# Two-layer recurrence: exact three-way bf16 split of the recurrent products, doubled layer-1 state kept beside its activations, reordered per-step work

A Trainium2 kernel in raw Bass, reviewed for correctness before it was run.

## The reference

~~~python
import numpy as np
import jax
import jax.numpy as jnp
def _softmax(x, axis=-1):
    return jax.nn.softmax(x, axis=axis)
def _gelu(x):
    return jax.nn.gelu(x, approximate=True)
def _silu(x):
    return jax.nn.silu(x)
def _sigmoid(x):
    return jax.nn.sigmoid(x)
def _layernorm(x, axis=-1, eps=1e-05):
    m = jnp.mean(x, axis=axis, keepdims=True)
    v = jnp.var(x, axis=axis, keepdims=True)
    return (x - m) / jnp.sqrt(v + eps)
def _scatter_add(tgt, idx, src, axis=0):
    return tgt.at[idx].add(src)
def _segment_sum(src, seg, n):
    return jax.ops.segment_sum(src, seg, n)
kernel_name = 'mk_cond_resid_d2_seqx_r8_c2f0b0'
def setup_inputs(seed: int=0):
    np.random.seed(seed)
    _w = jnp.asarray
    def _rec_inputs():
        import jax
        import jax.numpy as jnp
        _rk = jax.random.key(seed)
        x = -0.000125 + 0.9999 * jax.random.normal(jax.random.fold_in(_rk, 1), (32, 128, 128), jnp.float32)
        _lenS = 128 - jax.random.randint(jax.random.fold_in(_rk, 7), (32,), 0, max(1, 128 // 4) + 1, jnp.int32)
        _lenS2 = 128 - jax.random.randint(jax.random.fold_in(_rk, 8), (32,), 0, max(1, 128 // 4) + 1, jnp.int32)
        cond_1024 = -0.00493535 + 1.00056 * jax.random.normal(jax.random.fold_in(_rk, 11), (32, 128), jnp.float32)
        return (x, cond_1024)
    x, cond_1024 = _rec_inputs()
    def _L0_cond_setup():
        import jax, jax.numpy as jnp
        import numpy as np
        import math
        N, T, D, H = (64, 64, 128, 128)
        key = jax.random.key(seed)
        k1, k2, k3, k4 = jax.random.split(key, 4)
        x = jax.random.normal(k1, (N, T, D), dtype=jnp.float32)
        h0 = jax.random.normal(k2, (N, H), dtype=jnp.float32)
        Wx = jax.random.normal(k3, (D, 4 * H), dtype=jnp.float32) / math.sqrt(D)
        Wh = jax.random.normal(k4, (H, 4 * H), dtype=jnp.float32) / math.sqrt(H)
        b = jnp.zeros((4 * H,), dtype=jnp.float32)
        return {'x': x, 'h0': h0, 'Wx': Wx, 'Wh': Wh, 'b': b}
    _L0_cond_all = _L0_cond_setup()
    _L0_cond_in = {k: v for k, v in _L0_cond_all.items() if k in ('Wx', 'Wh', 'b')}
    del _L0_cond_all
    def _L1_cond_setup():
        import jax, jax.numpy as jnp
        from jax import lax
        import numpy as np
        B, T, U = (64, 64, 128)
        key = jax.random.key(seed)
        k1, k2, k3 = jax.random.split(key, 3)
        x = jax.random.normal(k1, (B, T, U), dtype=jnp.float32)
        h0 = jax.random.normal(k2, (B, U), dtype=jnp.float32)
        limit = float(np.sqrt(6.0 / (2 * U + 2 * U)))
        weight = jax.random.uniform(k3, (2 * U, 2 * U), minval=-limit, maxval=limit, dtype=jnp.float32)
        bias = jnp.zeros((2 * U,), dtype=jnp.float32)
        return {'x': x, 'h0': h0, 'weight': weight, 'bias': bias}
    _L1_cond_all = _L1_cond_setup()
    _L1_cond_in = {k: v for k, v in _L1_cond_all.items() if k in ('weight', 'bias')}
    del _L1_cond_all
    return {'x': x, 'cond_1024': cond_1024, 'L0_cond_Wx': _L0_cond_in['Wx'], 'L0_cond_Wh': _L0_cond_in['Wh'], 'L0_cond_b': _L0_cond_in['b'], 'L1_cond_weight': _L1_cond_in['weight'], 'L1_cond_bias': _L1_cond_in['bias']}
def reference(x, cond_1024, L0_cond_Wx, L0_cond_Wh, L0_cond_b, L1_cond_weight, L1_cond_bias):
    import jax
    import jax.numpy as jnp
    def _L0_cond_ref(x, h0, Wx, Wh, b):
        import jax, jax.numpy as jnp
        import numpy as np
        import math
        N, T, D, H = (64, 64, 128, 128)
        Hdim = h0.shape[1]
        xW = jnp.einsum('ntd,dg->ntg', x, Wx) + b
        def step(carry, xw_t):
            prev_h, prev_c = carry
            a = xw_t + prev_h @ Wh
            i = jax.nn.sigmoid(a[:, :Hdim])
            f = jax.nn.sigmoid(a[:, Hdim:2 * Hdim])
            o = jax.nn.sigmoid(a[:, 2 * Hdim:3 * Hdim])
            g = jnp.tanh(a[:, 3 * Hdim:])
            next_c = f * prev_c + i * g
            next_h = o * jnp.tanh(next_c)
            return ((next_h, next_c), next_h)
        c0 = jnp.zeros_like(h0)
        _, hs = jax.lax.scan(step, (h0, c0), jnp.swapaxes(xW, 0, 1))
        return jnp.swapaxes(hs, 0, 1)
    def _L1_cond_ref(x, h0, weight, bias):
        import jax, jax.numpy as jnp
        from jax import lax
        import numpy as np
        B, T, U = (64, 64, 128)
        units = h0.shape[-1]
        def step(h, xt):
            cell_inputs = jnp.concatenate([xt, h], axis=-1)
            m = cell_inputs @ weight + bias
            g_act = m[:, :units]
            c_act = m[:, units:]
            c = jnp.tanh(c_act)
            g = jax.nn.sigmoid(g_act + 1.0)
            h_new = g * h + (1.0 - g) * c
            return (h_new, h_new)
        xs = jnp.swapaxes(x, 0, 1)
        _, ys = lax.scan(step, h0, xs)
        return jnp.swapaxes(ys, 0, 1)
    x = x + _L0_cond_ref(x, cond_1024, L0_cond_Wx, L0_cond_Wh, L0_cond_b)
    x = x + _L1_cond_ref(x, cond_1024, L1_cond_weight, L1_cond_bias)
    return x
_drawn_inputs = setup_inputs
def setup_inputs(seed=0):
    import zlib
    import numpy as np
    out = dict(_drawn_inputs(seed))
    spreads = {'L0_cond_b': (0.0, 0.1), 'L1_cond_bias': (0.0, 0.1)}
    factors = {}
    for name, (base, spread) in spreads.items():
        noise = np.random.default_rng([zlib.crc32(name.encode()), seed]).standard_normal(out[name].shape)
        drawn = base * np.exp(spread * noise) if base else spread * noise
        out[name] = jnp.asarray(drawn.astype(out[name].dtype))
    for name, factor in factors.items():
        out[name] = (out[name] * factor).astype(out[name].dtype)
    return out
~~~

## The kernel before

This version passed the check below.

~~~python
import concourse.bass as bass
from concourse import mybir
from contextlib import ExitStack
F32 = mybir.dt.float32
BF16 = mybir.dt.bfloat16
ALU = mybir.AluOpType
ACT = mybir.ActivationFunctionType
P = 128
N = 32
T = 128
GS = 4
GROUPS = T // GS
BODY = 2 * GS
LAG = GS
GATES = ("o", "i", "f", "g")
SOURCE = {"i": 0, "f": 1, "o": 2, "g": 3}
NG = len(GATES)
def two_layer_recurrence(nc, x, h_first, wx, wh, b0, w1, b1, out):
    x_g = x.rearrange("n (g t) d -> g t n d", t=GS)
    out_g = out.rearrange("n (g t) d -> g t n d", t=GS)
    ctx = ExitStack()
    with ctx:
        def sb(name, shape, dt=F32):
            return ctx.enter_context(nc.sbuf_tensor(name, shape, dt))
        def bank(name):
            return ctx.enter_context(nc.psum_tensor(name, [P, 512], F32))
        def sem(name):
            return ctx.enter_context(nc.semaphore(name))
        x_rows = sb("x_rows", [P, 2, P])
        cond_rows = sb("cond_rows", [N, P])
        wx_raw = sb("wx_raw", [P, NG * P])
        wh_raw = sb("wh_raw", [P, NG * P])
        w1_raw = sb("w1_raw", [P, 2, 2 * P])
        bias_rows = sb("bias_rows", [P, P])
        wx_s = sb("wx_s", [P, NG, P])
        wh_s = sb("wh_s", [P, NG, P])
        w1_s = sb("w1_s", [P, 2, 2, P])
        rest_mid = sb("rest_mid", [P, P])
        rest_low = sb("rest_low", [P, P])
        part = sb("part", [P, 3, P], BF16)
        bias_lhs = sb("bias_lhs", [P, P], BF16)
        pick_sum = sb("pick_sum", [P, 6])
        pick = sb("pick", [P, 6], BF16)
        ident = sb("ident", [P, P])
        xT = sb("xT", [P, 2, GS, N])
        x1T = sb("x1T", [P, 2, GS, N])
        hT = sb("hT", [P, BODY, N])
        uT = sb("uT", [P, BODY, N])
        sumT = sb("sumT", [P, GS, N])
        acts = sb("acts", [P, 2, (NG + 1) * N])
        pair = sb("pair", [P, 2 * N])
        tanh_c = sb("tanh_c", [P, 2, N])
        acts1 = sb("acts1", [P, 2, 2 * N])
        diff = sb("diff", [P, N])
        gated = sb("gated", [P, N])
        out_rows = sb("out_rows", [P, 2, P])
        a0 = [bank(f"a0_{i}") for i in range(2)]
        ao = [bank(f"ao_{i}") for i in range(2)]
        a1 = [bank(f"a1_{i}") for i in range(2)]
        xT_ps = bank("xT_ps")
        out_ps = bank("out_ps")
        x_in = [sem(f"x_in{i}") for i in range(2)]
        cond_in = sem("cond_in")
        wx_in, wh_in, w1_in, b_in = sem("wx_in"), sem("wh_in"), sem("w1_in"), sem("b_in")
        out_stored = [sem(f"out_stored{i}") for i in range(2)]
        ident_zero, ident_ready = sem("ident_zero"), sem("ident_ready")
        rows_zero = sem("rows_zero")
        wx_ready, wh_ready, w1_ready = sem("wx_ready"), sem("wh_ready"), sem("w1_ready")
        bias_step, bias_ready = sem("bias_step"), sem("bias_ready")
        cond_turned = sem("cond_turned")
        ifg_summed, o_summed = sem("ifg_summed"), sem("o_summed")
        ifg_ready, o_ready = sem("ifg_ready"), sem("o_ready")
        pair_ready, cell_ready, tanh_c_ready = sem("pair_ready"), sem("cell_ready"), sem("tanh_c_ready")
        h_ready = sem("h_ready")
        a1_summed, acts1_ready = sem("a1_summed"), sem("acts1_ready")
        diff_ready, gated_ready = sem("diff_ready"), sem("gated_ready")
        u_ready = sem("u_ready")
        x_turned, xT_ready, x1_ready = sem("x_turned"), sem("xT_ready"), sem("x1_ready")
        sum_ready, out_turned, out_ready = sem("sum_ready"), sem("out_turned"), sem("out_ready")
        block = ctx.enter_context(nc.Block())
        def a0_group(c):
            return a0[c][:, 0:GS * 3 * N].rearrange("p (t g n) -> p t g n", t=GS, g=3)
        def ao_group(c):
            return ao[c][:, 0:GS * N].rearrange("p (t n) -> p t n", t=GS)
        def a0_step(j):
            o = (j % GS) * 3 * N
            return a0[j // GS % 2][:, o:o + 3 * N]
        def ao_step(j):
            o = (j % GS) * N
            return ao[j // GS % 2][:, o:o + N]
        def a1_step(j):
            o = (j % GS) * 2 * N
            return a1[j // GS % 2][:, o:o + 2 * N]
        def schedule(eng, body):
            body(0, True, False)
            with eng.Fori(BODY, T - BODY, BODY) as s0:
                body(s0, False, False)
            body(T - BODY, False, True)
        @block.gpsimd
        def _(pool):
            nc.gpsimd.memset(bias_rows[:, :], 0.0).then_inc(ident_zero, 1)
            nc.gpsimd.memset(ident[:, :], 0.0).then_inc(ident_zero, 1)
            pool.wait_ge(ident_zero, 2)
            nc.gpsimd.affine_select(out=ident[:, :], in_=ident[:, :], compare_op=ALU.not_equal, fill=1.0,
                                    base=0, pattern=[[-1, P]], channel_multiplier=1).then_inc(ident_ready, 1)
            nc.gpsimd.affine_select(out=bias_rows[:, :], in_=bias_rows[:, :], compare_op=ALU.not_equal,
                                    fill=1.0, base=-6, pattern=[[0, P]],
                                    channel_multiplier=1).then_inc(rows_zero, 1)
        @block.sync
        def _(sp):
            def load_x(g, slot):
                for t in range(GS):
                    sp.dma_start(x_rows[t * N:(t + 1) * N, slot, :], x_g[g, t]).then_inc(x_in[slot], 16)
            def store_out(g, slot):
                for t in range(GS):
                    sp.dma_start(out_g[g, t], out_rows[t * N:(t + 1) * N, slot, :]).then_inc(out_stored[slot], 16)
            load_x(0, 0)
            sp.dma_start(wx_raw[:, :], wx).then_inc(wx_in, 16)
            sp.dma_start(w1_raw[:, :, :], w1.rearrange("(h k) n -> k h n", h=2)).then_inc(w1_in, 16)
            load_x(1, 1)
            sp.wait_ge(x_turned, GS)
            load_x(2, 0)
            def body(s0, first, last):
                g0 = s0 // GS if isinstance(s0, int) else s0 // GS
                for c in range(2):
                    s = s0 + c * GS
                    if not (last):
                        sp.wait_ge(x_turned, s + 2 * GS)
                        load_x(g0 + c + 3, (c + 1) % 2) if not (last) else None
                    if not first:
                        sp.wait_ge(out_ready, s - GS)
                        store_out(g0 + c - 2, c)
            body(0, True, False)
            with sp.Fori(BODY, T - 2 * BODY, BODY) as s0:
                body(s0, False, False)
            for s in range(T - 2 * BODY, T, GS):
                g = s // GS
                if g + 3 < GROUPS:
                    sp.wait_ge(x_turned, s + 2 * GS)
                    load_x(g + 3, (g + 1) % 2)
                sp.wait_ge(out_ready, s - GS)
                store_out(g - 2, g % 2)
            for g in range(GROUPS, GROUPS + 2):
                sp.wait_ge(out_ready, GS * (g - 1))
                store_out(g - 2, g % 2)
            for c in range(2):
                sp.wait_ge(out_stored[c], 16 * GS * GROUPS // 2)
        @block.tensor
        def _(pe):
            def turn_x(slot):
                nc.tensor.transpose(xT_ps[:, 0:P], x_rows[:, slot, :], ident[:, :]).then_inc(x_turned, GS)
            def bias0(c):
                nc.tensor.matmul(a0_group(c), bias_lhs[:, :],
                                 pick[:, 1:NG].unsqueeze(1).unsqueeze(3).to_broadcast([P, GS, 3, N]),
                                 start=True, stop=False, skip_group_check=True)
                nc.tensor.matmul(ao_group(c), bias_lhs[:, :],
                                 pick[:, 0:1].unsqueeze(1).to_broadcast([P, GS, N]),
                                 start=True, stop=False, skip_group_check=True)
            def project0(c, q):
                nc.tensor.matmul(a0_group(c)[:, :, q - 1, :] if q else ao_group(c),
                                 wx_s[:, q, :], xT[:, c, :, :], start=False, stop=False, skip_group_check=True)
            def bias1(c):
                nc.tensor.matmul(a1[c][:, 0:GS * 2 * N].rearrange("p (t g n) -> p t g n", t=GS, g=2),
                                 bias_lhs[:, :],
                                 pick[:, NG:NG + 2].unsqueeze(1).unsqueeze(3).to_broadcast([P, GS, 2, N]),
                                 start=True, stop=False, skip_group_check=True)
            def project1(c, q):
                nc.tensor.matmul(a1[c][:, 0:GS * 2 * N].rearrange("p (t g n) -> p t g n", t=GS, g=2)[:, :, q, :],
                                 w1_s[:, 0, q, :], x1T[:, c, :, :], start=False, stop=False,
                                 skip_group_check=True)
            def layer0(s, j):
                pe.wait_ge(h_ready, s + 1)
                for q in (1, 2, 3, 0):
                    mm = nc.tensor.matmul(a0_step(j)[:, (q - 1) * N:q * N] if q else ao_step(j), wh_s[:, q, :],
                                          hT[:, (j - 1) % BODY, :], start=False, stop=True,
                                          skip_group_check=True)
                    if q == 3:
                        mm.then_inc(ifg_summed, 1)
                mm.then_inc(o_summed, 1)
            def layer1(r, j):
                pe.wait_ge(u_ready, r + 1)
                for q in range(2):
                    mm = nc.tensor.matmul(a1_step(j)[:, q * N:(q + 1) * N], w1_s[:, 1, q, :],
                                          uT[:, (j - 1) % BODY, :], start=False, stop=True,
                                          skip_group_check=True)
                mm.then_inc(a1_summed, 1)
            def start_layer1_group(r, c):
                pe.wait_ge(x1_ready, r + GS)
                bias1(c)
                project1(c, 0)
                project1(c, 1)
            pe.wait_ge(ident_ready, 1)
            pe.wait_ge(cond_in, 16)
            nc.tensor.transpose(out_ps[:, 0:N], cond_rows[:, :], ident[0:N, 0:N]).then_inc(cond_turned, 1)
            pe.wait_ge(x_in[0], 16 * GS)
            turn_x(0)
            pe.wait_ge(bias_ready, 1)
            bias0(0)
            pe.wait_ge(wx_ready, 1)
            pe.wait_ge(xT_ready, GS)
            for q in range(NG):
                project0(0, q)
            pe.wait_ge(wh_ready, 1)
            def body(s0, first, last):
                for j in range(BODY):
                    s, c, k = s0 + j, j // GS, j % GS
                    other = (c + 1) % 2
                    more = not (last and c == 1)
                    layer0(s, j)
                    if k == 0 and more:
                        pe.wait_ge(x_in[other], 16 * GS // BODY * (s0 + (1 if c else 0) * BODY + BODY) if c else
                                   16 * GS // BODY * (s0 + BODY))
                        turn_x(other)
                    if k == 0 and not (first and c == 0):
                        if first:
                            pe.wait_ge(w1_ready, 1)
                        start_layer1_group(s - LAG, other)
                    if not (first and c == 0):
                        layer1(s - LAG, (j - LAG) % BODY)
                    if k == 1 and more:
                        bias0(other)
                        pe.wait_ge(xT_ready, s - 1 + 2 * GS)
                        project0(other, 0)
                        project0(other, 1)
                    if k == 2:
                        if not first:
                            pe.wait_ge(sum_ready, s - 2 - GS)
                            nc.tensor.transpose(out_ps[:, 0:P], sumT[:, :, :].rearrange("p t n -> p (t n)"),
                                                ident[:, :]).then_inc(out_turned, GS)
                        if more:
                            project0(other, 2)
                    if k == 3 and more:
                        project0(other, 3)
            schedule(pe, body)
            start_layer1_group(T - LAG, 1)
            for k in range(GS):
                layer1(T - LAG + k, GS + k)
            for g in range(GROUPS, GROUPS + 2):
                pe.wait_ge(sum_ready, GS * (g - 1))
                if g > GROUPS:
                    pe.wait_ge(out_ready, GS * (g - 2))
                nc.tensor.transpose(out_ps[:, 0:P], sumT[:, :, :].rearrange("p t n -> p (t n)"),
                                    ident[:, :]).then_inc(out_turned, GS)
        @block.scalar
        def _(act):
            def copy_xT(c, count):
                act.wait_ge(x_turned, count)
                nc.scalar.activation(xT[:, c, :, :].rearrange("p t n -> p (t n)"), xT_ps[:, 0:P],
                                     ACT.Copy).then_inc(xT_ready, GS)
            def copy_out(c, count, stored):
                act.wait_ge(out_turned, count)
                if stored is not None:
                    act.wait_ge(out_stored[c], stored)
                nc.scalar.activation(out_rows[:, c, :], out_ps[:, 0:P], ACT.Copy).then_inc(out_ready, GS)
            def layer0(s, j):
                act.wait_ge(ifg_summed, s + 1)
                nc.scalar.activation(acts[:, j % 2, N:NG * N], a0_step(j),
                                     ACT.Tanh).then_inc(ifg_ready, 1)
                act.wait_ge(o_summed, s + 1)
                nc.scalar.activation(acts[:, j % 2, 0:N], ao_step(j), ACT.Tanh).then_inc(o_ready, 1)
                act.wait_ge(cell_ready, s + 1)
                nc.scalar.activation(tanh_c[:, j % 2, :], acts[:, (j + 1) % 2, NG * N:(NG + 1) * N], ACT.Tanh,
                                     scale=0.5).then_inc(tanh_c_ready, 1)
            def layer1(r, j):
                act.wait_ge(a1_summed, r + 1)
                nc.scalar.activation(acts1[:, j % 2, :], a1_step(j), ACT.Tanh).then_inc(acts1_ready, 1)
            act.dma_start(cond_rows[:, :], h_first).then_inc(cond_in, 16)
            act.dma_start(wh_raw[:, :], wh).then_inc(wh_in, 16)
            act.wait_ge(rows_zero, 1)
            b0_v = b0.rearrange("(g n) -> g n", n=P)
            b1_v = b1.rearrange("(g n) -> g n", n=P)
            for q in range(3):
                r = 32 * q
                act.dma_start(bias_rows[r:r + 1, :], b0_v[2:3, :]).then_inc(b_in, 16)
                act.dma_start(bias_rows[r + 1:r + 3, :], b0_v[0:2, :]).then_inc(b_in, 16)
                act.dma_start(bias_rows[r + 3:r + 4, :], b0_v[3:4, :]).then_inc(b_in, 16)
                act.dma_start(bias_rows[r + 4:r + 6, :], b1_v[:, :]).then_inc(b_in, 16)
            copy_xT(0, GS)
            def body(s0, first, last):
                for j in range(BODY):
                    s, c, k = s0 + j, j // GS, j % GS
                    layer0(s, j)
                    if not (first and c == 0):
                        layer1(s - LAG, (j - LAG) % BODY)
                    if k == 0 and not (last and c == 1):
                        copy_xT((c + 1) % 2, s + 2 * GS)
                    if k == 3 and not first:
                        copy_out(c, s - 3 - GS, 16 * GS // BODY * (s0 - BODY))
            body(0, True, False)
            body1 = lambda: None
            for j in range(BODY):
                s, c, k = BODY + j, j // GS, j % GS
                layer0(s, j)
                layer1(s - LAG, (j - LAG) % BODY)
                if k == 0:
                    copy_xT((c + 1) % 2, s + 2 * GS)
                if k == 3:
                    copy_out(c, s - 3 - GS, None)
            with act.Fori(2 * BODY, T - BODY, BODY) as s0:
                body(s0, False, False)
            body(T - BODY, False, True)
            for k in range(GS):
                layer1(T - LAG + k, GS + k)
            for g in range(GROUPS, GROUPS + 2):
                copy_out(g % 2, GS * (g - 1), 16 * GS * (g // 2 - 1))
        @block.vector
        def _(dve):
            steps = [0]
            def then(ins):
                steps[0] += 1
                ins.then_inc(bias_step, 1)
                dve.wait_ge(bias_step, steps[0])
            def layer0(s, j):
                b, nxt = j % 2, (j + 1) % 2
                dve.wait_ge(ifg_ready, s + 1)
                nc.vector.scalar_tensor_tensor(out=pair[:, :], in0=acts[:, b, N:3 * N], scalar=1.0,
                                               in1=acts[:, b, 3 * N:5 * N], op0=ALU.add,
                                               op1=ALU.mult).then_inc(pair_ready, 1)
                dve.wait_ge(pair_ready, s + 1)
                nc.vector.scalar_tensor_tensor(out=acts[:, nxt, NG * N:(NG + 1) * N], in0=pair[:, N:2 * N],
                                               scalar=0.5, in1=pair[:, 0:N], op0=ALU.mult,
                                               op1=ALU.add).then_inc(cell_ready, 1)
                dve.wait_ge(o_ready, s + 1)
                dve.wait_ge(tanh_c_ready, s + 1)
                nc.vector.scalar_tensor_tensor(out=hT[:, j, :], in0=acts[:, b, 0:N], scalar=1.0,
                                               in1=tanh_c[:, b, :], op0=ALU.add,
                                               op1=ALU.mult).then_inc(h_ready, 1)
            def layer1(r, j):
                b = j % 2
                dve.wait_ge(acts1_ready, r + 1)
                nc.vector.tensor_tensor(diff[:, :], uT[:, (j - 1) % BODY, :], acts1[:, b, N:2 * N],
                                        ALU.subtract).then_inc(diff_ready, 1)
                dve.wait_ge(diff_ready, r + 1)
                nc.vector.scalar_tensor_tensor(out=gated[:, :], in0=acts1[:, b, 0:N], scalar=1.0,
                                               in1=diff[:, :], op0=ALU.add, op1=ALU.mult).then_inc(gated_ready, 1)
                dve.wait_ge(gated_ready, r + 1)
                nc.vector.scalar_tensor_tensor(out=uT[:, j, :], in0=gated[:, :], scalar=0.5,
                                               in1=acts1[:, b, N:2 * N], op0=ALU.mult,
                                               op1=ALU.add).then_inc(u_ready, 1)
            def add_layer0(c, count):
                dve.wait_ge(h_ready, count + 1)
                nc.vector.scalar_tensor_tensor(out=x1T[:, c, :, :].rearrange("p t n -> p (t n)"),
                                               in0=hT[:, c * GS:(c + 1) * GS, :].rearrange("p t n -> p (t n)"),
                                               scalar=0.5, in1=xT[:, c, :, :].rearrange("p t n -> p (t n)"),
                                               op0=ALU.mult, op1=ALU.add).then_inc(x1_ready, GS)
            def add_layer1(c, count):
                dve.wait_ge(u_ready, count + 1)
                nc.vector.tensor_tensor(sumT[:, :, :].rearrange("p t n -> p (t n)"),
                                        uT[:, c * GS:(c + 1) * GS, :].rearrange("p t n -> p (t n)"),
                                        x1T[:, c, :, :].rearrange("p t n -> p (t n)"),
                                        ALU.add).then_inc(sum_ready, GS)
            nc.vector.memset(acts[:, 0, NG * N:(NG + 1) * N], 0.0)
            dve.wait_ge(rows_zero, 1)
            dve.wait_ge(b_in, 16 * 12)
            then(nc.vector.tensor_copy(part[:, 0, :], bias_rows[:, :]))
            then(nc.vector.tensor_tensor(rest_mid[:, :], bias_rows[:, :], part[:, 0, :], ALU.subtract))
            then(nc.vector.tensor_copy(part[:, 1, :], rest_mid[:, :]))
            then(nc.vector.tensor_tensor(rest_low[:, :], rest_mid[:, :], part[:, 1, :], ALU.subtract))
            then(nc.vector.tensor_copy(part[:, 2, :], rest_low[:, :]))
            then(nc.vector.memset(bias_lhs[:, :], 0.0))
            for q in range(3):
                r = 32 * q
                then(nc.vector.tensor_copy(bias_lhs[r:r + 32, :], part[r:r + 32, q, :]))
            dve.wait_ge(ident_ready, 1)
            then(nc.vector.tensor_tensor(pick_sum[:, :], ident[:, 0:6], ident[:, 32:38], ALU.add))
            then(nc.vector.tensor_tensor(pick_sum[:, :], pick_sum[:, :], ident[:, 64:70], ALU.add))
            then(nc.vector.tensor_tensor(pick_sum[:, 4:5], pick_sum[:, 4:5], ident[:, 6:7], ALU.add))
            then(nc.vector.tensor_copy(pick[:, :], pick_sum[:, :]))
            then(nc.vector.tensor_scalar(pick[:, 0:3], pick_sum[:, 0:3], 0.5, None, ALU.mult))
            nc.vector.tensor_scalar(pick[:, 4:5], pick_sum[:, 4:5], 0.5, None, ALU.mult).then_inc(bias_ready, 1)
            dve.wait_ge(cond_turned, 1)
            nc.vector.tensor_scalar(hT[:, BODY - 1, :], out_ps[:, 0:N], 2.0, None, ALU.mult).then_inc(h_ready, 1)
            nc.vector.tensor_copy(uT[:, BODY - 1, :], out_ps[:, 0:N]).then_inc(u_ready, 1)
            dve.wait_ge(wx_in, 16)
            for q, name in enumerate(GATES):
                src = SOURCE[name] * P
                ins = nc.vector.tensor_scalar(wx_s[:, q, :], wx_raw[:, src:src + P],
                                              1.0 if name == "g" else 0.5, None, ALU.mult)
            ins.then_inc(wx_ready, 1)
            dve.wait_ge(wh_in, 16)
            for q, name in enumerate(GATES):
                src = SOURCE[name] * P
                ins = nc.vector.tensor_scalar(wh_s[:, q, :], wh_raw[:, src:src + P],
                                              0.5 if name == "g" else 0.25, None, ALU.mult)
            ins.then_inc(wh_ready, 1)
            dve.wait_ge(w1_in, 16)
            nc.vector.tensor_scalar(w1_s[:, :, 0, :], w1_raw[:, :, 0:P], 0.5, None, ALU.mult)
            nc.vector.tensor_copy(w1_s[:, :, 1, :], w1_raw[:, :, P:2 * P]).then_inc(w1_ready, 1)
            def body(s0, first, last):
                for j in range(BODY):
                    s, c, k = s0 + j, j // GS, j % GS
                    layer0(s, j)
                    if not (first and c == 0):
                        layer1(s - LAG, (j - LAG) % BODY)
                    if k == 0 and not first:
                        add_layer1(c, s - GS)
                    if k == 3:
                        dve.wait_ge(xT_ready, s + 1)
                        add_layer0(c, s + 1)
            schedule(dve, body)
            for k in range(GS):
                layer1(T - LAG + k, GS + k)
                if k == 0:
                    add_layer1(0, T - GS)
            dve.wait_ge(out_turned, T - GS)
            add_layer1(1, T)
_INS = ["x", "cond_1024", "L0_cond_Wx", "L0_cond_Wh", "L0_cond_b", "L1_cond_weight", "L1_cond_bias"]
def kernel(**inputs):
    import numpy as _np
    import concourse.bacc as _bacc
    from concourse import mybir as _mybir
    from concourse.bass_utils import run_bass_kernel_spmd as _run
    nc = _bacc.Bacc("TRN2", target_bir_lowering=False, num_devices=1)
    arrays, args = {}, []
    for name in _INS:
        a = _np.ascontiguousarray(inputs[name])
        arrays[f"in_{name}_dram"] = a
        args.append(nc.dram_tensor(f"in_{name}_dram", a.shape, _mybir.dt.from_np(a.dtype), kind="ExternalInput").ap())
    shape = inputs["x"].shape
    out = nc.dram_tensor("out_0_dram", shape, F32, kind="ExternalOutput").ap()
    two_layer_recurrence(nc, *args, out)
    r = _run(nc, [arrays], core_ids=[0])
    return r.results[0]["out_0_dram"]
~~~

## The change

The recurrent matmuls of both layers move from fp32 to bf16. Weights are split once into three bf16 parts. Each new state is split into its upper bf16 half, the upper half of the remainder and an exact low part, and six products per gate recover fp32 accuracy. Layer 1 keeps twice its state in `acts1` beside tanh(g), tanh(-g) and tanh(c), so two vector instructions replace three in its update. Projections, sums and low-part splits are placed in the waiting gaps of the recurrent chain.

~~~diff
--- before.py
+++ after.py
@@ -32,10 +32,15 @@
         wh_raw = sb("wh_raw", [P, NG * P])
         w1_raw = sb("w1_raw", [P, 2, 2 * P])
         bias_rows = sb("bias_rows", [P, P])
         wx_s = sb("wx_s", [P, NG, P])
-        wh_s = sb("wh_s", [P, NG, P])
-        w1_s = sb("w1_s", [P, 2, 2, P])
+        w1x_s = sb("w1x_s", [P, 2, P])
+        wh_s = sb("wh_s", [P, NG * P])
+        wh_rest = sb("wh_rest", [P, 2, NG * P])
+        wh_part = sb("wh_part", [P, 3, NG * P], BF16)
+        w1h_s = sb("w1h_s", [P, 2 * P])
+        w1h_rest = sb("w1h_rest", [P, 2, 2 * P])
+        w1h_part = sb("w1h_part", [P, 3, 2 * P], BF16)
         rest_mid = sb("rest_mid", [P, P])
         rest_low = sb("rest_low", [P, P])
         part = sb("part", [P, 3, P], BF16)
         bias_lhs = sb("bias_lhs", [P, P], BF16)
@@ -44,16 +49,18 @@
         ident = sb("ident", [P, P])
         xT = sb("xT", [P, 2, GS, N])
         x1T = sb("x1T", [P, 2, GS, N])
         hT = sb("hT", [P, BODY, N])
-        uT = sb("uT", [P, BODY, N])
+        h_rest = sb("h_rest", [P, 2, N])
+        h_low = sb("h_low", [P, 2, N], BF16)
         sumT = sb("sumT", [P, GS, N])
         acts = sb("acts", [P, 2, (NG + 1) * N])
         pair = sb("pair", [P, 2 * N])
         tanh_c = sb("tanh_c", [P, 2, N])
-        acts1 = sb("acts1", [P, 2, 2 * N])
-        diff = sb("diff", [P, N])
-        gated = sb("gated", [P, N])
+        acts1 = sb("acts1", [P, BODY, 4, N])
+        pair1 = sb("pair1", [P, 2, N])
+        u_rest = sb("u_rest", [P, 2, N])
+        u_low = sb("u_low", [P, 2, N], BF16)
         out_rows = sb("out_rows", [P, 2, P])
         a0 = [bank(f"a0_{i}") for i in range(2)]
         ao = [bank(f"ao_{i}") for i in range(2)]
         a1 = [bank(f"a1_{i}") for i in range(2)]
@@ -72,13 +79,19 @@
         ifg_ready, o_ready = sem("ifg_ready"), sem("o_ready")
         pair_ready, cell_ready, tanh_c_ready = sem("pair_ready"), sem("cell_ready"), sem("tanh_c_ready")
         h_ready = sem("h_ready")
         a1_summed, acts1_ready = sem("a1_summed"), sem("acts1_ready")
-        diff_ready, gated_ready = sem("diff_ready"), sem("gated_ready")
-        u_ready = sem("u_ready")
+        h_rest_ready, h_low_ready = sem("h_rest_ready"), sem("h_low_ready")
+        pair1_ready = sem("pair1_ready")
+        u_ready, u_rest_ready, u_low_ready = sem("u_ready"), sem("u_rest_ready"), sem("u_low_ready")
+        split_step = sem("split_step")
         x_turned, xT_ready, x1_ready = sem("x_turned"), sem("xT_ready"), sem("x1_ready")
         sum_ready, out_turned, out_ready = sem("sum_ready"), sem("out_turned"), sem("out_ready")
         block = ctx.enter_context(nc.Block())
+        def upper(ap):
+            return ap.bitcast(BF16).rearrange("p (n two) -> p n two", two=2)[:, :, 1]
+        def u_of(j):
+            return acts1[:, (j + 1) % BODY, 2, :]
         def a0_group(c):
             return a0[c][:, 0:GS * 3 * N].rearrange("p (t g n) -> p t g n", t=GS, g=3)
         def ao_group(c):
             return ao[c][:, 0:GS * N].rearrange("p (t n) -> p t n", t=GS)
@@ -165,25 +178,38 @@
                                  pick[:, NG:NG + 2].unsqueeze(1).unsqueeze(3).to_broadcast([P, GS, 2, N]),
                                  start=True, stop=False, skip_group_check=True)
             def project1(c, q):
                 nc.tensor.matmul(a1[c][:, 0:GS * 2 * N].rearrange("p (t g n) -> p t g n", t=GS, g=2)[:, :, q, :],
-                                 w1_s[:, 0, q, :], x1T[:, c, :, :], start=False, stop=False,
+                                 w1x_s[:, q, :], x1T[:, c, :, :], start=False, stop=False,
                                  skip_group_check=True)
+            PRODUCTS = ((0, (0, 1, 2)), (1, (0, 1)), (2, (0,)))
             def layer0(s, j):
-                pe.wait_ge(h_ready, s + 1)
-                for q in (1, 2, 3, 0):
-                    mm = nc.tensor.matmul(a0_step(j)[:, (q - 1) * N:q * N] if q else ao_step(j), wh_s[:, q, :],
-                                          hT[:, (j - 1) % BODY, :], start=False, stop=True,
-                                          skip_group_check=True)
-                    if q == 3:
-                        mm.then_inc(ifg_summed, 1)
+                prev = (j - 1) % BODY
+                moving = (upper(hT[:, prev, :]), upper(h_rest[:, prev % 2, :]), h_low[:, prev % 2, :])
+                came = (h_ready, h_rest_ready, h_low_ready)
+                for m, weights in PRODUCTS:
+                    pe.wait_ge(came[m], s + 1)
+                    for q in (1, 2, 3, 0):
+                        for w in weights:
+                            mm = nc.tensor.matmul(a0_step(j)[:, (q - 1) * N:q * N] if q else ao_step(j),
+                                                  wh_part[:, w, q * P:(q + 1) * P], moving[m],
+                                                  start=False, stop=(m == 2), skip_group_check=True)
+                        if m == 2 and q == 3:
+                            mm.then_inc(ifg_summed, 1)
                 mm.then_inc(o_summed, 1)
-            def layer1(r, j):
-                pe.wait_ge(u_ready, r + 1)
-                for q in range(2):
-                    mm = nc.tensor.matmul(a1_step(j)[:, q * N:(q + 1) * N], w1_s[:, 1, q, :],
-                                          uT[:, (j - 1) % BODY, :], start=False, stop=True,
-                                          skip_group_check=True)
+            def layer1(r, j, between=()):
+                prev = (j - 1) % BODY
+                moving = (upper(u_of(prev)), upper(u_rest[:, prev % 2, :]), u_low[:, prev % 2, :])
+                came = (u_ready, u_rest_ready, u_low_ready)
+                for m, weights in PRODUCTS:
+                    for work in between[m:m + 1]:
+                        work()
+                    pe.wait_ge(came[m], r + 1)
+                    for q in range(2):
+                        for w in weights:
+                            mm = nc.tensor.matmul(a1_step(j)[:, q * N:(q + 1) * N],
+                                                  w1h_part[:, w, q * P:(q + 1) * P], moving[m],
+                                                  start=False, stop=(m == 2), skip_group_check=True)
                 mm.then_inc(a1_summed, 1)
             def start_layer1_group(r, c):
                 pe.wait_ge(x1_ready, r + GS)
                 bias1(c)
@@ -214,24 +240,29 @@
                     if k == 0 and not (first and c == 0):
                         if first:
                             pe.wait_ge(w1_ready, 1)
                         start_layer1_group(s - LAG, other)
-                    if not (first and c == 0):
-                        layer1(s - LAG, (j - LAG) % BODY)
+                    work = []
                     if k == 1 and more:
-                        bias0(other)
-                        pe.wait_ge(xT_ready, s - 1 + 2 * GS)
-                        project0(other, 0)
-                        project0(other, 1)
-                    if k == 2:
-                        if not first:
-                            pe.wait_ge(sum_ready, s - 2 - GS)
-                            nc.tensor.transpose(out_ps[:, 0:P], sumT[:, :, :].rearrange("p t n -> p (t n)"),
-                                                ident[:, :]).then_inc(out_turned, GS)
-                        if more:
-                            project0(other, 2)
+                        def open_next():
+                            bias0(other)
+                        def project_next(s=s, other=other):
+                            pe.wait_ge(xT_ready, s - 1 + 2 * GS)
+                            project0(other, 1)
+                        work = [open_next, project_next]
+                    if k == 2 and more:
+                        work = [lambda: project0(other, 2)]
                     if k == 3 and more:
-                        project0(other, 3)
+                        work = [lambda: project0(other, 3), lambda: project0(other, 0)]
+                    if first and c == 0:
+                        for w in work:
+                            w()
+                    else:
+                        layer1(s - LAG, (j - LAG) % BODY, work)
+                    if k == 2 and not first:
+                        pe.wait_ge(sum_ready, s - 2 - GS)
+                        nc.tensor.transpose(out_ps[:, 0:P], sumT[:, :, :].rearrange("p t n -> p (t n)"),
+                                            ident[:, :]).then_inc(out_turned, GS)
             schedule(pe, body)
             start_layer1_group(T - LAG, 1)
             for k in range(GS):
                 layer1(T - LAG + k, GS + k)
@@ -261,10 +292,14 @@
                 act.wait_ge(cell_ready, s + 1)
                 nc.scalar.activation(tanh_c[:, j % 2, :], acts[:, (j + 1) % 2, NG * N:(NG + 1) * N], ACT.Tanh,
                                      scale=0.5).then_inc(tanh_c_ready, 1)
             def layer1(r, j):
+                b = j % BODY
                 act.wait_ge(a1_summed, r + 1)
-                nc.scalar.activation(acts1[:, j % 2, :], a1_step(j), ACT.Tanh).then_inc(acts1_ready, 1)
+                nc.scalar.activation(acts1[:, b, 0:4:3, :], a1_step(j).rearrange("p (g n) -> p g n", g=2),
+                                     ACT.Tanh)
+                nc.scalar.activation(acts1[:, b, 1, :], a1_step(j)[:, 0:N], ACT.Tanh,
+                                     scale=-1.0).then_inc(acts1_ready, 1)
             act.dma_start(cond_rows[:, :], h_first).then_inc(cond_in, 16)
             act.dma_start(wh_raw[:, :], wh).then_inc(wh_in, 16)
             act.wait_ge(rows_zero, 1)
             b0_v = b0.rearrange("(g n) -> g n", n=P)
@@ -286,9 +321,8 @@
                         copy_xT((c + 1) % 2, s + 2 * GS)
                     if k == 3 and not first:
                         copy_out(c, s - 3 - GS, 16 * GS // BODY * (s0 - BODY))
             body(0, True, False)
-            body1 = lambda: None
             for j in range(BODY):
                 s, c, k = BODY + j, j // GS, j % GS
                 layer0(s, j)
                 layer1(s - LAG, (j - LAG) % BODY)
@@ -309,47 +343,66 @@
             def then(ins):
                 steps[0] += 1
                 ins.then_inc(bias_step, 1)
                 dve.wait_ge(bias_step, steps[0])
-            def layer0(s, j):
+            def layer0(s, j, after_pair=(), between=()):
                 b, nxt = j % 2, (j + 1) % 2
                 dve.wait_ge(ifg_ready, s + 1)
                 nc.vector.scalar_tensor_tensor(out=pair[:, :], in0=acts[:, b, N:3 * N], scalar=1.0,
                                                in1=acts[:, b, 3 * N:5 * N], op0=ALU.add,
                                                op1=ALU.mult).then_inc(pair_ready, 1)
+                for work in after_pair:
+                    work()
                 dve.wait_ge(pair_ready, s + 1)
                 nc.vector.scalar_tensor_tensor(out=acts[:, nxt, NG * N:(NG + 1) * N], in0=pair[:, N:2 * N],
                                                scalar=0.5, in1=pair[:, 0:N], op0=ALU.mult,
                                                op1=ALU.add).then_inc(cell_ready, 1)
-                dve.wait_ge(o_ready, s + 1)
+                for work in between:
+                    work()
                 dve.wait_ge(tanh_c_ready, s + 1)
                 nc.vector.scalar_tensor_tensor(out=hT[:, j, :], in0=acts[:, b, 0:N], scalar=1.0,
                                                in1=tanh_c[:, b, :], op0=ALU.add,
                                                op1=ALU.mult).then_inc(h_ready, 1)
+            def split_h(s, j):
+                dve.wait_ge(h_ready, s + 2)
+                nc.vector.tensor_tensor(h_rest[:, j % 2, :], hT[:, j % BODY, :], upper(hT[:, j % BODY, :]),
+                                        ALU.subtract).then_inc(h_rest_ready, 1)
+                dve.wait_ge(h_rest_ready, s + 2)
+                nc.vector.tensor_tensor(h_low[:, j % 2, :], h_rest[:, j % 2, :], upper(h_rest[:, j % 2, :]),
+                                        ALU.subtract).then_inc(h_low_ready, 1)
             def layer1(r, j):
-                b = j % 2
+                b = j % BODY
                 dve.wait_ge(acts1_ready, r + 1)
-                nc.vector.tensor_tensor(diff[:, :], uT[:, (j - 1) % BODY, :], acts1[:, b, N:2 * N],
-                                        ALU.subtract).then_inc(diff_ready, 1)
-                dve.wait_ge(diff_ready, r + 1)
-                nc.vector.scalar_tensor_tensor(out=gated[:, :], in0=acts1[:, b, 0:N], scalar=1.0,
-                                               in1=diff[:, :], op0=ALU.add, op1=ALU.mult).then_inc(gated_ready, 1)
-                dve.wait_ge(gated_ready, r + 1)
-                nc.vector.scalar_tensor_tensor(out=uT[:, j, :], in0=gated[:, :], scalar=0.5,
-                                               in1=acts1[:, b, N:2 * N], op0=ALU.mult,
+                nc.vector.scalar_tensor_tensor(out=pair1[:, :, :], in0=acts1[:, b, 0:2, :], scalar=1.0,
+                                               in1=acts1[:, b, 2:4, :], op0=ALU.add,
+                                               op1=ALU.mult).then_inc(pair1_ready, 1)
+                dve.wait_ge(pair1_ready, r + 1)
+                nc.vector.scalar_tensor_tensor(out=u_of(j), in0=pair1[:, 0, :], scalar=0.5,
+                                               in1=pair1[:, 1, :], op0=ALU.mult,
                                                op1=ALU.add).then_inc(u_ready, 1)
-            def add_layer0(c, count):
-                dve.wait_ge(h_ready, count + 1)
-                nc.vector.scalar_tensor_tensor(out=x1T[:, c, :, :].rearrange("p t n -> p (t n)"),
-                                               in0=hT[:, c * GS:(c + 1) * GS, :].rearrange("p t n -> p (t n)"),
-                                               scalar=0.5, in1=xT[:, c, :, :].rearrange("p t n -> p (t n)"),
-                                               op0=ALU.mult, op1=ALU.add).then_inc(x1_ready, GS)
+                split_u_high(r, j)
+            def split_u_high(r, j):
+                dve.wait_ge(u_ready, r + 2)
+                nc.vector.tensor_tensor(u_rest[:, j % 2, :], u_of(j), upper(u_of(j)),
+                                        ALU.subtract).then_inc(u_rest_ready, 1)
+            def split_u_low(r, j):
+                dve.wait_ge(u_rest_ready, r + 2)
+                nc.vector.tensor_tensor(u_low[:, j % 2, :], u_rest[:, j % 2, :], upper(u_rest[:, j % 2, :]),
+                                        ALU.subtract).then_inc(u_low_ready, 1)
+            def add_layer0(c, t0, t1):
+                return nc.vector.scalar_tensor_tensor(
+                    out=x1T[:, c, t0:t1, :].rearrange("p t n -> p (t n)"),
+                    in0=hT[:, c * GS + t0:c * GS + t1, :].rearrange("p t n -> p (t n)"), scalar=0.5,
+                    in1=xT[:, c, t0:t1, :].rearrange("p t n -> p (t n)"), op0=ALU.mult, op1=ALU.add)
             def add_layer1(c, count):
                 dve.wait_ge(u_ready, count + 1)
-                nc.vector.tensor_tensor(sumT[:, :, :].rearrange("p t n -> p (t n)"),
-                                        uT[:, c * GS:(c + 1) * GS, :].rearrange("p t n -> p (t n)"),
-                                        x1T[:, c, :, :].rearrange("p t n -> p (t n)"),
-                                        ALU.add).then_inc(sum_ready, GS)
+                runs = [(0, GS)] if c == 0 else [(0, GS - 1), (GS - 1, GS)]
+                for t0, t1 in runs:
+                    j = c * GS + t0 + 1
+                    ins = nc.vector.scalar_tensor_tensor(
+                        out=sumT[:, t0:t1, :], in0=acts1[:, j % BODY:j % BODY + t1 - t0, 2, :], scalar=0.5,
+                        in1=x1T[:, c, t0:t1, :], op0=ALU.mult, op1=ALU.add)
+                ins.then_inc(sum_ready, GS)
             nc.vector.memset(acts[:, 0, NG * N:(NG + 1) * N], 0.0)
             dve.wait_ge(rows_zero, 1)
             dve.wait_ge(b_in, 16 * 12)
             then(nc.vector.tensor_copy(part[:, 0, :], bias_rows[:, :]))
@@ -369,40 +422,72 @@
             then(nc.vector.tensor_scalar(pick[:, 0:3], pick_sum[:, 0:3], 0.5, None, ALU.mult))
             nc.vector.tensor_scalar(pick[:, 4:5], pick_sum[:, 4:5], 0.5, None, ALU.mult).then_inc(bias_ready, 1)
             dve.wait_ge(cond_turned, 1)
             nc.vector.tensor_scalar(hT[:, BODY - 1, :], out_ps[:, 0:N], 2.0, None, ALU.mult).then_inc(h_ready, 1)
-            nc.vector.tensor_copy(uT[:, BODY - 1, :], out_ps[:, 0:N]).then_inc(u_ready, 1)
+            nc.vector.tensor_scalar(u_of(BODY - 1), out_ps[:, 0:N], 2.0, None, ALU.mult).then_inc(u_ready, 1)
+            split_h(-1, BODY - 1)
+            split_u_high(-1, BODY - 1)
+            split_u_low(-1, BODY - 1)
             dve.wait_ge(wx_in, 16)
             for q, name in enumerate(GATES):
                 src = SOURCE[name] * P
                 ins = nc.vector.tensor_scalar(wx_s[:, q, :], wx_raw[:, src:src + P],
                                               1.0 if name == "g" else 0.5, None, ALU.mult)
             ins.then_inc(wx_ready, 1)
+            splits = [0]
+            def split_weights(scaled, rest, parts, ready):
+                def step(ins):
+                    splits[0] += 1
+                    ins.then_inc(split_step, 1)
+                    dve.wait_ge(split_step, splits[0])
+                step(nc.vector.tensor_copy(parts[:, 0, :], scaled))
+                step(nc.vector.tensor_tensor(rest[:, 0, :], scaled, parts[:, 0, :], ALU.subtract))
+                step(nc.vector.tensor_copy(parts[:, 1, :], rest[:, 0, :]))
+                nc.vector.tensor_tensor(parts[:, 2, :], rest[:, 0, :], parts[:, 1, :],
+                                        ALU.subtract).then_inc(ready, 1)
+            def scaled_by(dst, src, factor):
+                splits[0] += 1
+                nc.vector.tensor_scalar(dst, src, factor, None, ALU.mult).then_inc(split_step, 1)
             dve.wait_ge(wh_in, 16)
             for q, name in enumerate(GATES):
                 src = SOURCE[name] * P
-                ins = nc.vector.tensor_scalar(wh_s[:, q, :], wh_raw[:, src:src + P],
-                                              0.5 if name == "g" else 0.25, None, ALU.mult)
-            ins.then_inc(wh_ready, 1)
+                scaled_by(wh_s[:, q * P:(q + 1) * P], wh_raw[:, src:src + P], 0.5 if name == "g" else 0.25)
+            dve.wait_ge(split_step, splits[0])
+            split_weights(wh_s[:, :], wh_rest, wh_part, wh_ready)
             dve.wait_ge(w1_in, 16)
-            nc.vector.tensor_scalar(w1_s[:, :, 0, :], w1_raw[:, :, 0:P], 0.5, None, ALU.mult)
-            nc.vector.tensor_copy(w1_s[:, :, 1, :], w1_raw[:, :, P:2 * P]).then_inc(w1_ready, 1)
+            nc.vector.tensor_scalar(w1x_s[:, 0, :], w1_raw[:, 0, 0:P], 0.5, None, ALU.mult)
+            nc.vector.tensor_copy(w1x_s[:, 1, :], w1_raw[:, 0, P:2 * P])
+            scaled_by(w1h_s[:, 0:P], w1_raw[:, 1, 0:P], 0.25)
+            scaled_by(w1h_s[:, P:2 * P], w1_raw[:, 1, P:2 * P], 0.5)
+            dve.wait_ge(split_step, splits[0])
+            split_weights(w1h_s[:, :], w1h_rest, w1h_part, w1_ready)
             def body(s0, first, last):
                 for j in range(BODY):
                     s, c, k = s0 + j, j // GS, j % GS
-                    layer0(s, j)
-                    if not (first and c == 0):
+                    two = not (first and c == 0)
+                    after_pair, between = [], []
+                    if two and not (first and j == GS):
+                        after_pair = [lambda: split_u_low(s - LAG - 1, (j - LAG - 1) % BODY)]
+                    if k == 3:
+                        def add_first_steps():
+                            dve.wait_ge(xT_ready, s + 1)
+                            dve.wait_ge(h_ready, s + 1)
+                            add_layer0(c, 0, GS - 1)
+                        between = [add_first_steps]
+                    if k == 1 and not first:
+                        between = [lambda: add_layer1(c, s - 1 - GS)]
+                    layer0(s, j, after_pair, between)
+                    split_h(s, j)
+                    if k == 3:
+                        add_layer0(c, GS - 1, GS).then_inc(x1_ready, GS)
+                    if two:
                         layer1(s - LAG, (j - LAG) % BODY)
-                    if k == 0 and not first:
-                        add_layer1(c, s - GS)
-                    if k == 3:
-                        dve.wait_ge(xT_ready, s + 1)
-                        add_layer0(c, s + 1)
             schedule(dve, body)
             for k in range(GS):
+                split_u_low(T - LAG + k - 1, GS + k - 1)
+                if k == 1:
+                    add_layer1(0, T - GS)
                 layer1(T - LAG + k, GS + k)
-                if k == 0:
-                    add_layer1(0, T - GS)
             dve.wait_ge(out_turned, T - GS)
             add_layer1(1, T)
 _INS = ["x", "cond_1024", "L0_cond_Wx", "L0_cond_Wh", "L0_cond_b", "L1_cond_weight", "L1_cond_bias"]
 def kernel(**inputs):
~~~

## The check

The check is the build for the chip, then a run in the instruction-level simulator with its race detector on. The run must end, and the outputs must be finite and agree with the reference within bounds. The ways it can end:

A. it passes
B. a data race: two accesses to the same memory (SBUF, PSUM or DRAM) that nothing orders, a PSUM bank conflict among them
C. a semaphore race: a wait that different increments can meet, or an increment or clear that is not ordered with a wait and can change what the wait sees
D. deadlock or hang: instructions wait on each other for ever, whether the build finds the cycle, the simulator stops, or the run times out
E. NaN or inf turns up in an output or on the way
F. wrong values: finite, but they differ from the reference by more than the check allows
G. a read of memory that was never written or still holds another tile's data, or an access out of bounds
H. the build refuses the kernel: no space, an operand or instruction that the hardware rules do not allow, or a check of the builder such as low-precision accumulation
I. the chip stops the program with an error

## The review, before the run

**Layer-0 split counts.** After step s, `h_ready`, `h_rest_ready` and `h_low_ready` each stand at s+2, because the write of `hT` just before it and `split_h(-1, BODY - 1)` supply the first counts. PE waits `came[m]` at s+1, which is exactly step s-1. `h_rest` and `h_low` have two slots. DVE rewrites a slot at step s only after `ifg_ready` s+1, which follows all of PE's layer0(s-1). Safe.

**Layer-1 split counts.** Layer1(r) leaves `u_ready` and `u_rest_ready` at r+2. `split_u_low(s - LAG - 1)` runs at DVE step s and leaves `u_low_ready` at s-LAG+1, which is what PE's layer1(s-LAG) needs. At s=4 it is skipped, since r=-1 was done in the prologue. The tail's k=0 call gives 125 for PE's wait of 125. Slot reuse follows `acts1_ready`, hence PE's earlier products.

**Deadlock.** PE's layer1 waits on `u_low_ready`, which DVE produces after the pair of the same step. That pair needs only PE's layer0(s), issued earlier. `project_next` waits for a copy that ACT makes at the previous step, after PE's earlier layer1. `x1_ready` is raised before DVE blocks on `acts1_ready`. No cycle.

**`acts1`.** `u_of(j)` is column 2 of slot (j+1)%8; ACT writes columns 0, 3 and 1. `pair1` gives (1+t)u and (1-t)c, and half the first plus the second is 2h'. The hidden weights carry 0.25 and 0.5 to match. `add_layer1` reads slots 1..4 for c=0, and 5..7 then 0 for c=1, while layer 1 writes the other group's u slots. Those four u slots are next written one group later.

**Removed `o_ready` wait.** DVE now waits only on `tanh_c_ready`, raised by a later ACT instruction than the o activation. The passing version already relied on ordered ACT completion: the `out_ps` read in `copy_out` was ordered before PE's next transpose only through a later ACT increment. The first of the two layer-1 activations is covered the same way.

**PSUM banks.** `bias0(other)` moved earlier, but it still follows layer0(s) at k=1, whose `h_ready` wait covers ACT's last reads of `a0[other]` and `ao[other]` at s-2. All four `project0` calls land before the next group. The m=2, q=0 product after `ifg_summed` writes `ao`, not the `a0` bank ACT then reads. In `a1`, PE's next write waits `u_ready` r+2, after both ACT reads. `start=True` still opens each bank once per group.

**`x1T`, `sumT`, `xT`.** The sum at k=1 reads `x1T[c]` before `add_first_steps` overwrites it at k=3. The last quarter reads `hT` after `split_h` waited s+2, then raises `x1_ready`. ACT's next copy over that `xT` slot comes after `cell_ready` of the following step, hence after this read. PE's transpose of `sumT` at k=2 precedes layer0 of k=3, which DVE waits for before its next sum. `sum_ready` reaches 120 in the body, 124 in the tail, then 128, as PE expects.

**Weights.** `split_step` is raised and waited only by DVE, and each dependent step waits. `w1x_s` has no increment of its own but precedes `w1_ready` in order, as the old weight writes did.

**Python.** Closures over `s`, `c`, `other` run in their own iteration. No reference to `uT`, `w1_s`, `diff` or `gated` remains.

**Numerics.** Truncation leaves 16 bits, then 8, so `h_low` and `u_low` are exact in bf16. The dropped products are near fp32 rounding.

**Least trust.** `ap.bitcast(BF16)` must double the last dimension of a slice, and `0:4:3` must yield two elements. Both look well formed (contiguous last dimension, element-aligned, upper half at index 1), but no line in the earlier version exercises them.

A 78%, B 6%, C 2%, D 2%, E 1%, F 4%, G 1%, H 6%, I 0%

Forecast: A.

## The result

The version passed the check.

## Why

No earlier try and no run with a part left out is shown. The pass says the whole held; the reasons below come from reading the code. Every slip named is not run.

**Split state.** The prologue calls `split_h(-1, BODY - 1)`, `split_u_high` and `split_u_low` give each split count its first increment; the first `h_ready` and `u_ready` increments come from the two writes just before them. After step s, `h_ready`, `h_rest_ready` and `h_low_ready` stand at s+2, and PE waits `pe.wait_ge(came[m], s + 1)`, which is step s-1. At s=4 the guard `if two and not (first and j == GS)` skips a second split of r=-1. Without the guard, `u_low_ready` would run one ahead, and PE could read an old `u_low`.

**Low part of layer 1.** On DVE, `split_u_low` of r-1 runs in `after_pair`, ahead of the wait `dve.wait_ge(acts1_ready, r + 1)` in the same step. PE's layer1(r) needs that count before it can raise `a1_summed`. Moved after the `acts1_ready` wait, the split would stand behind a wait that PE cannot satisfy without it, and the engines would stop.

**Two-slot buffers.** `h_rest` and `h_low` slot s%2 was last read by PE's layer0(s-1). DVE rewrites it after `ifg_ready` s+1, which follows the m=2, q=3 product of PE's layer0(s) and so all of layer0(s-1). The `u` slots follow `acts1_ready` in the same way.

**Partial sums.** The increment is under `if m == 2 and q == 3`. The only product of that step's layer0 left after it is q=0, and it writes `ao`, while ACT reads `a0`. Had the old test `q == 3` stayed inside the new loop, `ifg_summed` would rise three times a step, and ACT could read `a0` while PE still wrote that bank.

**Earlier work on PSUM.** At k=1, `bias0(other)` still follows layer0(s), whose `h_ready` wait covers ACT's last reads of those banks at s-2. All four `project0` calls of a group are issued by k=3, ahead of the layer0 that adds to them.

**`acts1`.** ACT writes columns `0:4:3` and 1, and DVE keeps the state in column 2 of slot (j+1)%8, so they touch different bytes. `pair1` holds (1+t)u and (1-t)c. Half the first plus the second is twice the new state, because u is twice the old one. The factors 0.25 and 0.5 on `w1h_s`, and 0.5 in `add_layer1`, undo that doubling. Keeping 0.5 and 1.0 there would double the recurrent term.

**Sums and slots.** In the body, `add_layer1` runs at k=1 and waits `u_ready` s-4, which is the count after r=s-6, the last step of its group. For c=1 its slots are 5, 6, 7 and 0, hence the two runs.

**Dropped wait.** DVE now reads the o gate after `tanh_c_ready` alone. The tanh_c activation is later in ACT's order than the o activation. The first layer-1 activation is likewise covered by the second's increment. With the race detector on, the check accepted both.

**Numerics.** Truncating a 24-bit significand to 8 bits leaves at most 16; a second truncation leaves at most 8, so `h_low` and `u_low` are exact in bf16. The largest dropped product is m=2 with w=1, at most about 2^-14 times 2^-8 of the full product if the weight conversion rounds to nearest, which nothing shown states.

**Not settled.** The error margin is not printed. Nor does the result say through which edge the detector ordered the o gate, or whether the change is faster.

## On a chip

The reads of the o gate and of the first layer-1 activation rest on a later ACT instruction's increment, that is, on in-order completion and landing of ACT writes; the Trainium skill's PSUM page calls that queue strict FIFO, but shows no measurement of this case. The skill's page on ScalarE activation LUTs says tanh comes from a table generated to a budget of 4 ulp. How that error grows over 128 recurrent steps on a chip rests on nothing shown.

## The review in hindsight

The forecast was right. One step it rested on was counting the state semaphores of both layers from the prologue, including the skipped call at s=4 and the tail's 125, and then showing that DVE makes layer 1's low part after the pair of the same step, which needs only PE's layer0(s).

The review also met the removed `o_ready` wait squarely. It did not treat a missing wait as a race, but found the later ACT increment that covers it, and a place where the passing version already relied on such an edge: the `out_ps` read before the next transpose.

The place it trusted least, `ap.bitcast(BF16)` and `0:4:3`, was accepted by the build, and the outputs agreed with the reference. That doubt could not be closed from the earlier version, so keeping some chance on H was fair. The numerics line, "near fp32 rounding", gave no size for the dropped products; working it out would have taken one more line.

## What to carry to other kernels

When a state is split into parts that become ready at different times, count each part's semaphore from its initial value, and check that the late part is produced ahead of any wait that depends on its consumer. When a wait is removed, look for an increment carried by a later instruction of the same compute engine that the reader still waits on before calling it a race; a later DMA's increment, or one on a nop, does not by itself show that the earlier work has landed. When one product becomes several, recheck which instruction carries the increment and which bank the products after it write.
